# A change to a kernel

A Trainium2 kernel in raw Bass. Each change is traced through the code before it is run; then its result is given, and at the end why.

## The inputs

From the reference program:

~~~python
kernel_name = 'mk_decoder_preln_d1_seqx_r8_d90bc3'
~~~

The reference program's inputs, by name, type and shape:

~~~text
x: float32 [64, 64, 128]
ctx_1024: float32 [64, 64, 128]
L0_attn_W_DQ: float32 [128, 32]
L0_attn_b_DQ: float32 [32]
L0_attn_W_UQ: float32 [32, 1024]
L0_attn_b_UQ: float32 [1024]
L0_attn_W_DKV: float32 [128, 32]
L0_attn_b_DKV: float32 [32]
L0_attn_W_UK: float32 [32, 1024]
L0_attn_b_UK: float32 [1024]
L0_attn_W_UV: float32 [32, 1024]
L0_attn_b_UV: float32 [1024]
L0_attn_W_QR: float32 [32, 256]
L0_attn_b_QR: float32 [256]
L0_attn_W_KR: float32 [128, 32]
L0_attn_b_KR: float32 [32]
L0_attn_W_O: float32 [1024, 128]
L0_attn_b_O: float32 [128]
L0_xattn_Wg: float32 [128, 8]
L0_xattn_bg: float32 [8]
L0_xattn_W1: float32 [8, 128, 512]
L0_xattn_b1: float32 [8, 512]
L0_xattn_W2: float32 [8, 512, 128]
L0_xattn_b2: float32 [8, 128]
L0_ffn_gate_w: float32 [32, 128]
L0_ffn_gate_bias: float32 [32]
L0_ffn_w_gate: float32 [32, 64, 128]
L0_ffn_w_up: float32 [32, 64, 128]
L0_ffn_w_down: float32 [32, 128, 64]
L0_ffn_sh_gate: float32 [128, 128]
L0_ffn_sh_up: float32 [128, 128]
L0_ffn_sh_down: float32 [128, 128]
~~~

## The kernel

This version passes the check below. Parts that the changes do not touch are left out, as marked.

~~~python
import math
from contextlib import ExitStack
import concourse.bass as bass
from concourse import mybir
F32 = mybir.dt.float32
F32R = mybir.dt.float32r
ALU = mybir.AluOpType
ACT = mybir.ActivationFunctionType
AX = mybir.AxisListType
ds = bass.ds
P = 128
T, D = 4096, 128
NT = T // P
ST = 512
NS = T // ST
TPS = ST // P
S = 64
SPT = P // S
H, DK, DC, DR = 8, 128, 32, 32
QR = DC + 1
KV = DC + DR
KS = 3 * DC + 2
KLOW = slice(2 * DC, KS - 1)
E1, F1 = 8, 512
FB = F1 // P
NC1 = E1 * FB
E2, I2 = 32, 64
NP2 = E2 // 2
NC2 = NP2 + 1
GR, GE, TOPG = 8, 4, 4
NG = NC2 // 4 * 3 + 1
NP = 4
DEPTH = 6
RAWS = 5
SCALE2 = 2.5
EPS = 1e-5
SM_SCALE = 1.0 / math.sqrt(DK + DR)
HUGE = 1e30
LAG = (4, 3)
HLAG = (1, 1)
NB = (4, 6)
RB = 3
GATE_BANKS = ((0, 1, 4, 5), (0, 1))
SLOTS = (dict(accS=4, tp=6, x2=7, trstd=10, txn=13, txT_ps=15, txT=16, lg=17, sc=19,
              pstat=19, prstd=20, pxn=23, pxT_ps=25, pxT=26, fxl=27, chl=27, c_ps=28, cT=29),
         dict(accS=3, tp=4, x2=5, pstat=1, prstd=3, pxn=6, pxT_ps=8, pxT=9, fxl=10,
              rt_a=3, rt_b=5, rt_c=8, chl=11, c_ps=13, cT=14))
def since(p, buffers, chunks):
    if p >= buffers:
        return buffers
    before = max(q for q in range(chunks) if q % buffers == p % buffers)
    return p + chunks - before
class Chain:
    def __init__(self, eng, sem, per=0):
        self.eng, self.sem, self.per, self.base, self.k = eng, sem, per, 0, 0
    def round(self, j):
        self.base, self.k = j * self.per, 0
    def done(self, ins):
        self.k += 1
        ins.then_inc(self.sem, 1)
        self.eng.wait_ge(self.sem, self.base + self.k)
    def end(self):
        assert self.k == self.per, (self.k, self.per)
def decoder_kernel(nc, x, ctx_in, W_DQ, b_DQ, W_UQ, b_UQ, W_DKV, b_DKV, W_UK, b_UK, W_UV, b_UV, W_QR, b_QR,
                   W_KR, b_KR, W_O, b_O, Wg, bg, W1, b1, W2, b2, gate_w, gate_bias, w_gate, w_up, w_down,
                   sh_gate, sh_up, sh_down, out):
    def tiles(ap):
        return ap.rearrange("b s d -> (b s) d").rearrange("(t p) d -> p t d", p=P)
    def row(ap):
        return ap.rearrange("(o n) -> o n", o=1)
    def col(ap):
        return ap.rearrange("(n o) -> n o", o=1)
    x_v, out_v, ctx_v = tiles(x), tiles(out), tiles(ctx_in)
    with ExitStack() as stack:
        def allocator(st):
            return lambda name, shape, dt=F32: st.enter_context(nc.sbuf_tensor(name, shape, dt))
        sb = allocator(stack)
        bank = [stack.enter_context(nc.psum_tensor(f"bank{i}", [P, 512], F32)) for i in range(8)]
        x_all = sb("x_all", [P, NT, D])
        W1h, W1l = (sb(n, [P, NC1, P], F32R) for n in ("W1h", "W1l"))
        Gh, Gl = (sb(n, [P, NC2, P], F32R) for n in ("Gh", "Gl"))
        Uh, Ul = (sb(n, [P, NC2, P], F32R) for n in ("Uh", "Ul"))
        Dh, Dl = (sb(n, [P, NC2, P], F32R) for n in ("Dh", "Dl"))
        sel = sb("sel", [2 * E2, NP2, P], F32R)
        b2h, b2l = (sb(n, [2 * E2, D], F32R) for n in ("b2h", "b2l"))
        b1T = sb("b1T", [P, NC1])
        gwT = sb("gwT", [P, E2])
        gbias = sb("gbias", [P, E2])
        ident = sb("ident", [P, P])
        before = sb("before", [P, GR, GR])
        mhalf = sb("mhalf", [P, NT])
        meps = sb("meps", [P, TPS])
# ... lines 93 to 99 left out
        with ExitStack() as outer:
            sb = allocator(outer)
            GA = sb("GA", [P, H, KS], F32R)
            GB = sb("GB", [KV + 2, H, KS], F32R)
# ... lines 104 to 109 left out
            cqz = sb("cqz", [KS, 2, TPS, SPT, P], F32R)
            kvB = sb("kvB", [KV + 2, 2, ST], F32R)
            vh, vl = (sb(n, [P, 2, TPS * SPT, 2, 2, DC], F32R) for n in ("vh", "vl"))
            lgt, pick, pick2 = (sb(n, [P, NT, E1]) for n in ("lgt", "pick", "pick2"))
            best, key, wsum = (sb(n, [P, NT, 1]) for n in ("best", "key", "wsum"))
            rev = sb("rev", [P, E1])
            with ExitStack() as st:
# ... lines 117 to 121 left out
                wo_a = a("wo_a", [P, H, D])
                hq = a("hq", [P, H, KS])
                hk = a("hk", [P, H, QR])
                hv = a("hv", [P, H, 2, 2, DC])
                hvb = a("hvb", [P, H, 1])
                gt = a("gt", [P, H, KS])
                kbh, kbl = (w[:, :, 0:KS].bitcast(F32R) for w in (wq_a, wk_a))
                wdq_f, wkv_f = a("wdq_f", [P, 3 * DC]), a("wkv_f", [P, 2 * KV])
                sel_f = a("sel_f", [2 * E2, E2])
                b1f = a("b1f", [NC1, P])
                gwf = a("gwf", [E2, D])
                bo_row = a("bo_row", [1, D])
                brow, gbrow = a("brow", [1, E1]), a("gbrow", [1, E2])
                bgb = a("bgb", [P, E1])
                ones_r = a("ones_r", [1, P])
                wg_a = a("wg_a", [P, E1])
                cst = stage[:, :, :].rearrange("p b (t d) -> p b t d", t=TPS)
                cxT = (hq[:, :, :].rearrange("p h c -> p (h c)")[:, 0:ST],
                       hv[:, 0:4, :, :, :].rearrange("p h r j c -> p (h r j c)"))
                st6 = pick[:, :, 0:6]
            with ExitStack() as st:
                a = allocator(st)
                xn = a("xn", [P, TPS, D])
                mvs = a("mvs", [P, TPS, 2])
                xnh, xnl = (a(n, [P, ST], F32R) for n in ("xnh", "xnl"))
                kvS = a("kvS", [2 * KV, 2, ST], F32R)
                ckvD = a("ckvD", [DC, TPS * SPT, 2, S])
                kF = a("kF", [KS, 2, ST])
                kst = a("kst", [KS, 2, H, P], F32R)
                smax = a("smax", [P, NP, H, 1])
                sm = a("sm", [P, NP, H * S])
                rden = a("rden", [P, NP, H, 1])
                ph, pl = (a(n, [P, H * S], F32R) for n in ("ph", "pl"))
                uS = a("uS", [P, H // 2, P], F32R)
        with ExitStack() as st:
            a = allocator(st)
            W2h, W2l = (a(n, [P, NC1, D], F32R) for n in ("W2h", "W2l"))
            fxh, fxl = (a(n, [P, 2 * ST], F32R) for n in ("fxh", "fxl"))
            cT = a("cT", [2 * E2, 2 * ST], F32R)
            chl = a("chl", [P, TPS, 2 * E2], F32R)
            r_s = a("r_s", [P, RB, ST])
            t_s = a("t_s", [P, RB, ST])
            hidden1 = [a(n, [P, NB[0], ST], F32R) for n in ("hh", "hl")]
            accS = a("accS", [P, ST])
            st6p, st6t = (a(n, [P, TPS, 6]) for n in ("st6p", "st6t"))
            mvp, mvt = (a(n, [P, TPS, 2]) for n in ("mvp", "mvt"))
            xnp, xnt = (a(n, [P, TPS, D]) for n in ("xnp", "xnt"))
            xTt = a("xTt", [P, ST])
            sb_s, msk, rep = (a(n, [P, TPS, E2]) for n in ("sb_s", "msk", "rep"))
            pairs = a("pairs", [P, TPS * GR, 6])
            gsc = a("gsc", [P, TPS, GR])
            cmp1, cmp2 = (a(n, [P, TPS, GR, GR]) for n in ("cmp1", "cmp2"))
            grank = a("grank", [P, TPS, GR, 1])
            top8 = a("top8", [P, TPS, 8])
            csum = a("csum", [P, TPS, 1])
        def hidden(k, part, p):
            b = p % NB[k]
            if k == 0:
                return hidden1[part][:, b, :]
            return (W2h, W2l)[part][:, b * FB:(b + 1) * FB, :].rearrange("p b d -> p (b d)")
        def gate_bank(k, p):
            return bank[GATE_BANKS[k][p % len(GATE_BANKS[k])]]
        def sem(name):
            return stack.enter_context(nc.semaphore(name))
        s_small, s_b2in, s_xin, s_rsh = (sem(n) for n in ("small_in", "b2_in", "x_in", "raw_shared_in"))
        s_raw = [sem(f"raw_in{i}") for i in range(RAWS)]
        s_ctx = [sem(f"ctx_in{i}") for i in range(2)]
        s_stage = [sem(f"stage_in{i}") for i in range(2)]
        s_zero, s_consts, s_b2split, s_split = (sem(n) for n in ("b2_zeroed", "consts", "b2_split", "w12_split"))
        s_pchain, s_dchain = sem("pool_chain"), sem("dve_chain")
        s_stat, s_rstd1 = sem("ln1_stats"), sem("ln1_rstd")
        s_ctp, s_cxT, s_lg1, s_lgt, s_c1 = (
            sem(n) for n in ("ctx_transposed", "ctxT", "router1_logits", "router1_logits_read", "c1"))
        s_shift, s_exp1 = sem("router1_shifted"), sem("router1_exp")
        s_rows, s_rowsS = sem("rows_spread"), sem("rows_read")
        s_hps, s_hT, s_gps, s_G = (sem(n) for n in ("heads_transposed", "hT", "absorbed", "absorbed_read"))
        s_gt, s_gdup, s_kb, s_kbrow, s_gsplit, s_nlow = (
            sem(n) for n in ("gt", "gt_twice", "key_bias", "key_bias_rows", "attn_weights_split", "nov_low"))
        s_orow, s_ops, s_obias = sem("orow"), sem("orow_spread"), sem("obias")
        s_f2ps, s_f2h, s_f2l = sem("f2_transposed"), sem("f2_high"), sem("f2_low")
        A = {n: sem("at_" + n) for n in (
            "xn xb xnT_ps xnh xnl cq_ps cqh cq kv_ps kvh kv v_ps vh v k_ps kh kl kvB s_ps sm exp p pT_ps ph pl "
            "u_ps uh ul o_ps x1 mvs max sum rden").split()}
        F = [{n: sem(f"f{k}_{n}") for n in (
            "up gate bc act m1 t hh hl dn acc accS tp x2 pstat prstd pxn pxT_ps fxh fxl chl c_ps cT chain tchain "
            "tstat trstd txn txT_ps txT lg sc").split()} for k in (1, 2)]
        s_out = sem("out_done")
        N_SMALL = 16 * (4 + 3 + 1 + 2 + 3 + 4 + 2 + 6)
        NCH = (NC1, NC2)
        def f2_dst(g):
            if g < NG - 1:
                hi, lo = ((Gh, Gl), (Uh, Ul), (Dh, Dl))[g // 4]
                c = g % 4 * 4
                return [(hi[:, c:c + 4, :], lo[:, c:c + 4, :], slice(0, 4))]
            return [(hi[:, NP2:NC2, :], lo[:, NP2:NC2, :], slice(n, n + 1))
                    for n, (hi, lo) in enumerate(((Gh, Gl), (Uh, Ul), (Dh, Dl)))]
        def f2_bank(g):
            return bank[6 + g % 2][:, :].rearrange("p (a b) -> p a b", a=4)
        def apart(dve):
            dve.memset(spare[:, :], 0.0)
        def supertile(n, s):
            return (n - s) // TPS + s // TPS if isinstance(n, int) else pair_of[0] * 2 + s // TPS
        pair_of = [None]
        def tokens(ap, b):
            return ap.rearrange("p (k b s) -> p k b s", b=SPT, s=S)[:, :, b, :]
        def attention(eng, slot, head_stage, slot_rest, after=None, at_end=None, reads_head=False,
                      early_head=False):
            tiles = 2 * TPS
            mr_parity = lambda s: (1 + (s - 1) // TPS) % 2
            def body(j, first=False, last=False):
                pair_of[0] = j
                for s in range(tiles):
                    n = j * tiles + s
                    live = lambda n, back: not (first and s < back)
                    ahead = not (last and s >= TPS)
                    m = 2 * j + 1 + s // TPS
                    if reads_head:
                        stage, mr = (s - 1) % TPS, 2 * j + 1 + (s - 1) // TPS
                        has = not (first and s == 0) and not (last and s > TPS)
                        early = early_head and stage < TPS - 1
                        if has and early:
                            head_stage(mr, mr_parity(s), stage)
                        slot(n, s, live, None)
                        if has and not early:
                            head_stage(mr, mr_parity(s), stage)
                        slot_rest(n, s, live, None)
                    else:
                        m = m if ahead else None
                        slot(n, s, live, m)
                        if ahead and s % TPS < TPS - 1:
                            head_stage(m, (1 + s // TPS) % 2, s % TPS)
                        slot_rest(n, s, live, m if s % TPS == TPS - 1 else None)
                        if ahead and s % TPS == TPS - 1:
                            head_stage(m, (1 + s // TPS) % 2, s % TPS)
                    if after is not None and s % TPS == TPS - 2 and not last:
                        after(2 * j + 2 + s // TPS)
                    if at_end is not None and last and s > TPS:
                        at_end(s - tiles)
# ... lines 260 to 272 left out
            def load_ctx(i):
                sp.dma_start(cst[:, i % 2, :, :], ctx_v[:, i * TPS:(i + 1) * TPS, :]).then_inc(s_ctx[i % 2], 16)
            def load_raw(g):
                w, e = (w_gate, w_up, w_down)[g // 4], slice(g % 4 * 8, g % 4 * 8 + 8)
                if g < 8:
                    dst, src = raw[:, g % RAWS, :, :], w[e].rearrange("e i h -> (e i) h").rearrange(
                        "(j p) h -> p j h", p=P)
                else:
                    dst = raw[:, g % RAWS, :, :].rearrange("p b h -> p (b h)").rearrange("p (e i) -> p e i", e=8)
                    src = w[e].rearrange("e h i -> h e i")
                sp.dma_start(dst, src).then_inc(s_raw[g % RAWS], 16)
# ... lines 284 to 322 left out
        def _(pool):
            ch = Chain(pool, s_pchain)
            def split(high, low, src):
                ch.done(pool.tensor_scalar(high, src, 1.0, 0.0, ALU.mult, ALU.add))
                return pool.tensor_tensor(low, src, high.bitcast(F32), ALU.subtract)
# ... lines 328 to 340 left out
            pool.affine_select(out=before[:, :, :], in_=before[:, :, :], compare_op=ALU.is_gt, fill=0.0,
                               base=0, pattern=[[1, GR], [-1, GR]], channel_multiplier=0).then_inc(s_consts, 1)
            for z in (vh, vl):
                pool.memset(z[:, :, :, :, :, :].bitcast(F32), 0.0)
# ... lines 345 to 362 left out
            def split_w(n):
                pool.wait_ge(s_stage[n % 2], 16 * (n // 2 + 1))
                wh, wl = (W1h, W1l) if n < E1 else (W2h, W2l)
                c = n % E1 * FB
                split(wh[:, c:c + FB, :].rearrange("p b d -> p (b d)"), wl[:, c:c + FB, :].rearrange("p b d -> p (b d)"),
                      stage[:, n % 2, :]).then_inc(s_split, 1)
            pool.wait_ge(s_obias, 1)
            def add_obias(m):
                pool.wait_ge(A["xn"], m + 1)
                xs = x_all[:, ds(m * TPS, TPS), :]
                pool.tensor_tensor(xs, xs, obias[:, :].unsqueeze(1).to_broadcast([P, TPS, D]), ALU.add)\
                    .then_inc(A["xb"], 1)
                pool.wait_ge(A["xb"], m + 1)
            def low_keys(n, s, half):
                pool.wait_ge(A["kh"], 2 * n + half + 1)
                at = kst[KLOW, s % 2, 4 * half:4 * half + 4, :].rearrange("p h t -> p (h t)")
                pool.tensor_tensor(at, kF[KLOW, half, :], at.bitcast(F32), ALU.subtract).then_inc(A["kl"], 1)
                pool.wait_ge(A["kl"], 2 * n + half + 1)
            def copy_kv(m, q):
                pool.wait_ge(A["kvh"], m + 1)
                kv = kvS[0:KV, q, :].bitcast(F32)
                pool.tensor_tensor(kvB[0:KV, q, :], kv, one[0:KV, :].to_broadcast([KV, ST]), ALU.mult).then_inc(A["kvB"], 1)
                pool.wait_ge(A["kvB"], m + 1)
            def body(j, first=False, last=False):
                for s in range(2 * TPS):
                    if s % TPS == 0 and not (last and s == TPS):
                        add_obias(2 * j + 1 + s // TPS)
                    if s % TPS == 3 and not (last and s > TPS):
                        copy_kv(2 * j + 1 + s // TPS, (1 + s // TPS) % 2)
                    low_keys(j * 2 * TPS + s, s, 0)
                    if not (first and s < 2):
                        normalise_p(j * 2 * TPS + s - 2, s - 2)
                    low_keys(j * 2 * TPS + s, s, 1)
                    if first:
                        split_w(s)
                        pool.wait_ge(s_split, s + 1)
            def normalise_p(n, s):
                pool.wait_ge(A["rden"], n + 1)
                at = sm[:, s % NP, :].rearrange("p (h t) -> p h t", h=H)
                pool.tensor_tensor(at, at, rden[:, s % NP, :, :].to_broadcast([P, H, S]), ALU.mult)\
                    .then_inc(A["p"], 1)
                pool.wait_ge(A["p"], n + 1)
            add_obias(0)
            copy_kv(0, 0)
            body(0, first=True)
            with pool.Fori(1, NS // 2 - 1) as j:
                body(j)
            body(NS // 2 - 1, last=True)
            def rstd(f, stat, name, mv, j):
                pool.wait_ge(f[stat], j + 1)
                pool.tensor_tensor(mv[:, :, 1], mv[:, :, 1], meps[:, :], ALU.add).then_inc(f[name], 1)
                pool.wait_ge(f[name], 2 * j + 1)
                pool.tensor_tensor(mv[:, :, 1], mv[:, :, 1], mhalf[:, 0:TPS], ALU.pow).then_inc(f[name], 1)
            for n in range(NT - 2, NT):
                normalise_p(n, n)
            pool.wait_ge(s_c1, 1)
            for k in range(2):
                f, slots, chunks = F[k], SLOTS[k], NCH[k]
                def body(i, first=False, last=False):
                    for p in range(chunks):
                        if k == 0 and first and p % FB == 0:
                            split_w(E1 + p // FB)
                        if k == 0 and not first and p == slots["trstd"]:
                            rstd(f, "tstat", "trstd", mvt, i - 1)
                        if not last and p == slots["prstd"]:
                            rstd(f, "pstat", "prstd", mvp, i + 1)
                        pool.wait_ge(f["hh"], i * chunks + p + 1)
                        pool.tensor_tensor(hidden(k, 1, p), t_s[:, p % RB, :], hidden(k, 0, p).bitcast(F32),
                                           ALU.subtract).then_inc(f["hl"], 1)
                rstd(f, "pstat", "prstd", mvp, 0)
                body(0, first=True)
                with pool.Fori(1, NS - 1) as i:
                    body(i)
                body(NS - 1, last=True)
                if k == 0:
                    rstd(f, "tstat", "trstd", mvt, NS - 1)
        @block.scalar
        def _(act):
            def copy(dst, src):
                return act.activation(dst, src, ACT.Copy)
            for dst, b in ((wq_a, b_UQ), (wk_a, b_UK), (wv_a, b_UV)):
                act.dma_start(dst[DC:QR, :, :], b.rearrange("(o h k) -> o h k", o=1, h=H)).then_inc(s_small, 16)
            wkv_v = wkv_f[:, :].rearrange("p (r k) -> p r k", r=2)
            small = [(wdq_f[:, :].rearrange("p (r c) -> p r c", r=3), W_DQ.unsqueeze(1).to_broadcast([P, 3, DC])),
                     (wkv_v[:, :, 0:DC], W_DKV.unsqueeze(1).to_broadcast([P, 2, DC])),
                     (wkv_v[:, :, DC:KV], W_KR.unsqueeze(1).to_broadcast([P, 2, DR]))]
            small += [(bq[r * DC:(r + 1) * DC, :], col(b_DQ)) for r in range(3)]
            small += [(bkv[r * KV:r * KV + DC, :], col(b_DKV)) for r in range(2)]
            small += [(bkv[r * KV + DC:(r + 1) * KV, :], col(b_KR)) for r in range(2)]
            small += [(wqr_a[0:DC, :, DC:2 * DC], W_QR.rearrange("c (h r) -> c h r", h=H)),
                      (wqr_a[DC:QR, :, DC:2 * DC], b_QR.rearrange("(o h r) -> o h r", o=1, h=H)),
                      (wg_a[:, :], Wg), (bo_row[:, :], row(b_O)),
                      (brow[:, :], row(bg)), (gbrow[:, :], row(gate_bias)),
                      (b1f[:, :], b1.rearrange("e (b p) -> (e b) p", p=P)), (gwf[:, :], gate_w)]
            for dst, src in small:
                act.dma_start(dst, src).then_inc(s_small, 16)
            act.wait_ge(s_zero, 1)
            for half in range(2):
                act.dma_start(b2f[half * E2:half * E2 + 2 * E1:2, :], b2).then_inc(s_b2in, 16)
            act.wait_ge(s_rows, 1)
            copy(gbias[:, :], bank[7][:, 64:64 + E2])
            copy(bgb[:, :], bank[7][:, 128:128 + E1])
            copy(b1T[:, :], bank[6][:, 0:NC1])
            copy(gwT[:, :], bank[6][:, 128:128 + E2]).then_inc(s_rowsS, 1)
            heads = [bank[3 + n][:, 0:H * QR].rearrange("p (h c) -> p h c", h=H) for n in range(3)]
            act.wait_ge(s_hps, 1)
            copy(hq[:, :, 0:3 * DC].rearrange("p h (r c) -> p h r c", r=3),
                 heads[0][:, :, 0:DC].unsqueeze(2).to_broadcast([P, H, 3, DC]))
            copy(hq[:, :, 3 * DC:KS], heads[0][:, :, DC:QR].to_broadcast([P, H, 2])).then_inc(s_hT, 1)
            act.wait_ge(s_hps, 2)
            copy(hk[:, :, :], heads[1]).then_inc(s_hT, 1)
            act.wait_ge(s_hps, 3)
            act.wait_ge(s_consts, 8)
            for j in range(2):
                for r in range(2):
                    copy(hv[:, j:H:2, r, j, :], heads[2][:, j:H:2, 0:DC])
            copy(hvb[:, :, :], heads[2][:, :, DC:QR]).then_inc(s_hT, 1)
            act.wait_ge(s_gps, 1)
            for half in range(2):
                gp = bank[3 + half][0:QR, 0:4 * KS].rearrange("p (h c) -> p h c", h=4)
                hs = slice(4 * half, 4 * half + 4)
                copy(gt[0:DC, hs, :], gp[0:DC, :, :])
                copy(kbh[DC:QR, hs, :], gp[DC:QR, :, :])
            qr = bank[5][DC:2 * DC, 0:H * QR].rearrange("p (h c) -> p h c", h=H)
            copy(gt[DC:2 * DC, :, 0:3 * DC].rearrange("p h (r c) -> p h r c", r=3),
                 qr[:, :, 0:DC].unsqueeze(2).to_broadcast([DC, H, 3, DC]))
            copy(gt[DC:2 * DC, :, 3 * DC:KS], qr[:, :, DC:QR].to_broadcast([DC, H, 2])).then_inc(s_gt, 1)
            act.wait_ge(s_gps, 2)
            copy(Novh[:, :, :], bank[7][:, :].rearrange("p (k d) -> p k d", k=H // 2)).then_inc(s_G, 1)
            for i in range(NS):
                act.wait_ge(s_ctp, i + 1)
                copy(cxT[i % 2], bank[i % 2][:, :]).then_inc(s_cxT, 1)
            act.wait_ge(s_ops, 1)
            copy(obias[:, :], bank[6][:, 384:384 + D]).then_inc(s_obias, 1)
            def head_stage(m, q, stage):
                if stage == 0:
                    act.wait_ge(A["xnT_ps"], m + 1)
                    copy(xnh[:, :], bank[1][:, :]).then_inc(A["xnh"], 1)
                if stage == 1:
                    act.wait_ge(A["cq_ps"], m + 1)
                    for b in range(SPT):
                        ins = act.activation(cqz[0:3 * DC, q, :, b, b * S:(b + 1) * S],
                                             tokens(bank[1][0:3 * DC, :], b), ACT.Identity, bias=bq[:, :])
                    ins.then_inc(A["cqh"], 1)
                if stage == 2:
                    act.wait_ge(A["kv_ps"], m + 1)
                    act.activation(kvS[:, q, :], bank[1][:, :], ACT.Identity, bias=bkv[:, :])
                    act.activation(ckvD[:, :, :, :], bank[1][0:DC, :].rearrange("p (b s) -> p b s", s=S).unsqueeze(2)
                                   .to_broadcast([DC, TPS * SPT, 2, S]), ACT.Identity, bias=bkv[0:DC, :])\
                        .then_inc(A["kvh"], 1)
                if stage == 3:
                    act.wait_ge(A["v_ps"], m + 1)
                    vp = bank[5][:, 0:TPS * SPT * DC].rearrange("p (b c) -> p b c", c=DC)
                    for j in range(2):
                        at = slice(j * S, (j + 1) * S)
                        ins = copy(vh[at, q, :, :, j, :], vp[at, :, :].unsqueeze(2).to_broadcast(
                            [S, TPS * SPT, 2, DC]))
                    ins.then_inc(A["vh"], 1)
            def slot(n, s, live, m):
                if live(n, 5):
                    act.wait_ge(A["u_ps"], n - 5 + 1)
                    copy(uS[:, :, :], bank[7][:, :].rearrange("p (k t) -> p k t", t=P)).then_inc(A["uh"], 1)
                if live(n, 2):
                    act.wait_ge(A["sm"], n - 2 + 1)
                    at = sm[:, (s - 2) % NP, :]
                    act.activation(at, at, ACT.Exp, scale=SM_SCALE).then_inc(A["exp"], 1)
            def slot_rest(n, s, live, m):
                if live(n, 4):
                    act.wait_ge(A["pT_ps"], n - 4 + 1)
                    copy(ph[:, :], bank[6][:, :]).then_inc(A["ph"], 1)
                if live(n, 0):
                    for half in range(2):
                        act.wait_ge(A["k_ps"], 2 * n + half + 1)
                        copy(kst[:, s % 2, 4 * half:4 * half + 4, :].rearrange("p h t -> p (h t)"),
                             bank[2 + half][0:KS, :])
                        if live(n, 1):
                            act.wait_ge(A["kl"], 2 * (n - 1) + half + 1)
                        copy(kF[KLOW, half, :], bank[2 + half][KLOW, :]).then_inc(A["kh"], 1)
            for stage_ in range(4):
                head_stage(0, 0, stage_)
            def router1_exp(k):
                if k == 0:
                    act.wait_ge(s_shift, 1)
                    act.activation(lgt[:, :, :], lgt[:, :, :], ACT.Exp).then_inc(s_exp1, 1)
            attention(act, slot, head_stage, slot_rest, at_end=router1_exp, reads_head=True, early_head=True)
            for k in range(2):
                f, slots, chunks = F[k], SLOTS[k], NCH[k]
                def prep_x(j):
                    act.wait_ge(f["pxT_ps"], j + 1)
                    copy(fxh[:, ds((j % 2) * ST, ST)], bank[7][:, :]).then_inc(f["fxh"], 1)
                def prep_c(j):
                    act.wait_ge(f["c_ps"], j + 1)
                    copy(cT[:, ds((j % 2) * ST, ST)], bank[7][0:2 * E2, :]).then_inc(f["cT"], 1)
                def acc_out(j):
                    if k == 0:
                        act.wait_ge(f["acc"], j + 1)
                    else:
                        act.wait_ge(f["dn"], (j + 1) * chunks)
                    copy(accS[:, :], bank[6][:, :]).then_inc(f["accS"], 1)
                def tail_x(j):
                    act.wait_ge(f["txT_ps"], j + 1)
                    copy(xTt[:, :], bank[7][:, :]).then_inc(f["txT"], 1)
                def tail_sc(j):
                    act.wait_ge(f["lg"], j + 1)
                    act.activation(scores[:, ds(j * TPS, TPS), :],
                                   bank[7][:, 0:TPS * E2].rearrange("p (t e) -> p t e", t=TPS),
                                   ACT.Sigmoid).then_inc(f["sc"], 1)
                def high(n, p, wrapped):
                    act.wait_ge(f["t"], n + 1)
                    if p >= NB[k] or wrapped:
                        act.wait_ge(f["dn"], n - since(p, NB[k], chunks) + 1)
                    copy(hidden(k, 0, p), t_s[:, p % RB, :]).then_inc(f["hh"], 1)
                def body(i, first=False, last=False):
                    for p in range(chunks):
                        n = i * chunks + p
                        if not first and p == slots["accS"]:
                            acc_out(i - 1)
                        if k == 0 and not first and p == slots["txT"]:
                            tail_x(i - 1)
                        if k == 0 and not first and p == slots["sc"]:
                            tail_sc(i - 1)
                        if not last and p == slots["pxT"]:
                            prep_x(i + 1)
                        if not last and p == slots["cT"]:
                            prep_c(i + 1)
                        act.wait_ge(f["gate"], n + 1)
                        if not first or p >= RB:
                            act.wait_ge(f["t"], n - since(p, RB, chunks) + 1)
                        if k == 0:
                            act.activation(r_s[:, p % RB, :], gate_bank(k, p)[:, :], ACT.Relu, bias=b1T[:, p:p + 1])\
                                .then_inc(f["act"], 1)
                        else:
                            act.activation(r_s[:, p % RB, :], gate_bank(k, p)[:, :], ACT.Silu)\
                                .then_inc(f["act"], 1)
                        if p >= HLAG[k]:
                            high(n - HLAG[k], p - HLAG[k], not first)
                        elif not first:
                            high(n - HLAG[k], p - HLAG[k] + chunks, True)
                prep_x(0)
                prep_c(0)
                body(0, first=True)
                with act.Fori(1, NS - 1) as i:
                    body(i)
                body(NS - 1, last=True)
                for p in range(chunks - HLAG[k], chunks):
                    high((NS - 1) * chunks + p, p, True)
                acc_out(NS - 1)
                if k == 0:
                    tail_x(NS - 1)
                    tail_sc(NS - 1)
        @block.vector
        def _(dve):
            tt, ts = dve.tensor_tensor, dve.tensor_scalar
            ch = Chain(dve, s_dchain)
            ch.done(dve.memset(cqz[:, :, :, :, :].bitcast(F32), 0.0))
            for b in range(SPT):
                for q in range(2):
                    dve.memset(cqz[3 * DC:KS, q, :, b, b * S:(b + 1) * S].bitcast(F32), 1.0)
            dve.memset(kvB[KV:KV + 2, :, :].bitcast(F32), 1.0)
            for g in range(NG):
                dve.wait_ge(s_f2ps, g + 1)
                for hi, lo, part in f2_dst(g):
                    ins = dve.tensor_copy(hi, f2_bank(g)[:, part, :])
                ins.then_inc(s_f2h, 1)
                dve.wait_ge(s_f2h, g + 1)
                for hi, lo, part in f2_dst(g):
                    ins = tt(lo, f2_bank(g)[:, part, :], hi.bitcast(F32), ALU.subtract)
                ins.then_inc(s_f2l, 1)
            for t in range(NT):
                if t == 0:
                    dve.wait_ge(s_xin, 16 * 2)
                ins = dve.bn_stats(st6[:, t, :], x_all[:, t, :])
            ch.done(ins)
# ... lines 636 to 654 left out
            def first_of(dst, values, top, k):
                ch.done(dve.tensor_reduce(top[:, :, :], values, AX.X, ALU.max))
                ch.done(tt(dst[:, :, :], values, top[:, :, :].to_broadcast([P, NT, E1]), ALU.is_equal))
                ch.done(tt(dst[:, :, :], dst[:, :, :], rev_b, ALU.mult))
                ch.done(dve.tensor_reduce(k[:, :, :], dst[:, :, :], AX.X, ALU.max))
                ch.done(tt(dst[:, :, :], dst[:, :, :], k[:, :, :].to_broadcast([P, NT, E1]), ALU.is_equal))
# ... lines 661 to 675 left out
            def router1_weights():
                dve.wait_ge(s_exp1, 1)
                ch.done(tt(pick[:, :, :], lgt[:, :, :], pick[:, :, :], ALU.mult))
                ch.done(dve.tensor_reduce(wsum[:, :, :], pick[:, :, :], AX.X, ALU.add))
                ch.done(dve.reciprocal(wsum[:, :, :], wsum[:, :, :]))
                ch.done(tt(pick[:, :, :], pick[:, :, :], wsum[:, :, :].to_broadcast([P, NT, E1]), ALU.mult))
                dve.tensor_copy(c1[:, :, :].rearrange("p t (e q) -> p (t e) q", q=2),
                                pick[:, :, :].rearrange("p t e -> p (t e)").unsqueeze(2)
                                .to_broadcast([P, NT * E1, 2])).then_inc(s_c1, 1)
# ... lines 685 to 688 left out
            def normalise1(m):
                dve.tensor_copy(mvs[:, :, :], mv1[:, ds(m * TPS, TPS), :]).then_inc(A["mvs"], 1)
                dve.wait_ge(A["mvs"], m + 1)
                for t in range(TPS):
                    ins = ts(xn[:, t, :].unsqueeze(1), x_all[:, ds(m * TPS + t, 1), :], mvs[:, t, 0:1], mvs[:, t, 1:2],
                             ALU.subtract, ALU.mult)
                ins.then_inc(A["xn"], 1)
# ... lines 696 to 758 left out
            for k in range(2):
                f, slots, chunks = F[k], SLOTS[k], NCH[k]
                pc = Chain(dve, f["chain"], (2, 20)[k])
                tc = Chain(dve, f["tchain"], 1)
                def stats(j, st_buf, mv, chain, out_name):
                    for t in range(TPS):
                        ins = dve.bn_stats(st_buf[:, t, :], x_all[:, ds(j * TPS + t, 1), :].rearrange("p a d -> p (a d)"))
                    chain.done(ins)
                    apart(dve)
                    for t in range(TPS):
                        ins = dve.bn_aggr(mv[:, t, :], st_buf[:, t, :])
                    ins.then_inc(f[out_name], 1)
                def normalise(j, dst, mv, rstd, out_name):
                    dve.wait_ge(f[rstd], 2 * (j + 1))
                    for t in range(TPS):
                        ins = ts(dst[:, t, :].unsqueeze(1), x_all[:, ds(j * TPS + t, 1), :], mv[:, t, 0:1],
                                 mv[:, t, 1:2], ALU.subtract, ALU.mult)
                    ins.then_inc(f[out_name], 1)
                def low_x(j):
                    dve.wait_ge(f["fxh"], j + 1)
                    at = ds((j % 2) * ST, ST)
                    tt(fxl[:, at], bank[7][:, :], fxh[:, at].bitcast(F32), ALU.subtract).then_inc(f["fxl"], 1)
                def residual(j):
                    dve.wait_ge(f["tp"], j + 1)
                    xs = x_all[:, ds(j * TPS, TPS), :]
                    tt(xs, xs, bank[7][:, :].rearrange("p (t d) -> p t d", t=TPS), ALU.add).then_inc(f["x2"], 1)
                def split_c1(j):
                    cj = c1[:, ds(j * TPS, TPS), :]
                    pc.done(dve.tensor_copy(chl[:, :, 0:2 * E1], cj))
                    tt(chl[:, :, E2:E2 + 2 * E1], cj, chl[:, :, 0:2 * E1].bitcast(F32), ALU.subtract)\
                        .then_inc(f["chl"], 1)
                def route_groups(j):
                    pc.done(tt(sb_s[:, :, :], scores[:, ds(j * TPS, TPS), :],
                               gbias[:, :].unsqueeze(1).to_broadcast([P, TPS, E2]), ALU.add))
                    v = sb_s[:, :, :].rearrange("p t (g e) -> p (t g) e", e=GE)
                    tt(pairs[:, :, 0:3], v[:, :, 0:3], v[:, :, 1:4], ALU.add)
                    tt(pairs[:, :, 3:5], v[:, :, 0:2], v[:, :, 2:4], ALU.add)
                    pc.done(tt(pairs[:, :, 5:6], v[:, :, 0:1], v[:, :, 3:4], ALU.add))
                    pc.done(dve.tensor_reduce(gsc[:, :, :].rearrange("p t g -> p (t g)"), pairs[:, :, :], AX.X, ALU.max))
                def route_rank(j):
                    other = gsc[:, :, :].unsqueeze(2).to_broadcast([P, TPS, GR, GR])
                    own = gsc[:, :, :].unsqueeze(3).to_broadcast([P, TPS, GR, GR])
                    tt(cmp1[:, :, :, :], other, own, ALU.is_gt)
                    pc.done(tt(cmp2[:, :, :, :], other, own, ALU.is_equal))
                    pc.done(tt(cmp2[:, :, :, :], cmp2[:, :, :, :],
                               before[:, :, :].unsqueeze(1).to_broadcast([P, TPS, GR, GR]), ALU.mult))
                    pc.done(tt(cmp1[:, :, :, :], cmp1[:, :, :, :], cmp2[:, :, :, :], ALU.add))
                    pc.done(dve.tensor_reduce(grank[:, :, :, :], cmp1[:, :, :, :], AX.X, ALU.add))
                    pc.done(ts(grank[:, :, :, :], grank[:, :, :, :], float(TOPG), None, ALU.is_lt))
                def route_experts(j):
                    pc.done(tt(msk[:, :, :].rearrange("p t (g e) -> p (t g) e", e=GE),
                               sb_s[:, :, :].rearrange("p t (g e) -> p (t g) e", e=GE),
                               grank[:, :, :, :].rearrange("p t g o -> p (t g) o").to_broadcast([P, TPS * GR, GE]),
                               ALU.mult))
                    apart(dve)
# ... lines 814 to 821 left out
                def route_weights(j):
                    pc.done(tt(rep[:, :, :], rep[:, :, :], scores[:, ds(j * TPS, TPS), :], ALU.mult))
                    pc.done(dve.tensor_reduce(csum[:, :, :], rep[:, :, :], AX.X, ALU.add))
                    pc.done(ts(csum[:, :, :], csum[:, :, :], 1e-20, None, ALU.add))
                    pc.done(dve.reciprocal(csum[:, :, :], csum[:, :, :]))
                    pc.done(ts(csum[:, :, :], csum[:, :, :], SCALE2, None, ALU.mult))
                    pc.done(tt(rep[:, :, :], rep[:, :, :], csum[:, :, :].to_broadcast([P, TPS, E2]), ALU.mult))
                    pc.done(dve.tensor_copy(chl[:, :, 0:E2], rep[:, :, :]))
                    tt(chl[:, :, E2:2 * E2], rep[:, :, :], chl[:, :, 0:E2].bitcast(F32), ALU.subtract)\
                        .then_inc(f["chl"], 1)
                def prep_step(p, j):
                    if p == slots["pstat"]:
                        pc.round(j)
                        stats(j, st6p, mvp, pc, "pstat")
                    if k == 1 and p == slots["rt_a"]:
                        route_groups(j)
                    if k == 1 and p == slots["rt_b"]:
                        route_rank(j)
                    if p == slots["pxn"]:
                        normalise(j, xnp, mvp, "prstd", "pxn")
                    if k == 1 and p == slots["rt_c"]:
                        route_experts(j)
                    if p == slots["fxl"]:
                        low_x(j)
                    if p == slots["chl"]:
                        if k == 0:
                            split_c1(j)
                        else:
                            route_weights(j)
                        pc.end()
                def tail_step(p, j):
                    if p == slots["x2"]:
                        residual(j)
                        if k == 0:
                            tc.round(j)
                            dve.wait_ge(f["x2"], j + 1)
                            apart(dve)
                            stats(j, st6t, mvt, tc, "tstat")
                    if k == 0 and p == slots["txn"]:
                        normalise(j, xnt, mvt, "trstd", "txn")
                def body(i, first=False, last=False):
                    for p in range(chunks):
                        n = i * chunks + p
                        if not first:
                            tail_step(p, i - 1)
                        if not last:
                            prep_step(p, i + 1)
                        wrapped = not first or p >= RB
                        r, t = r_s[:, p % RB, :], t_s[:, p % RB, :]
                        dve.wait_ge(f["act"], n + 1)
                        if k == 0:
                            if p % FB == 0:
                                dve.wait_ge(f["bc"], i * E1 + p // FB + 1)
                            if wrapped:
                                dve.wait_ge(f["hl"], n - since(p, RB, chunks) + 1)
                            tt(t, r, bank[2 + p // FB % 2][:, :], ALU.mult).then_inc(f["t"], 1)
                            continue
                        dve.wait_ge(f["up"], n + 1)
                        if p < NP2:
                            tt(r, r, bank[4 + p % 2][:, :], ALU.mult).then_inc(f["m1"], 1)
                            dve.wait_ge(f["m1"], i * NP2 + p + 1)
                            dve.wait_ge(f["bc"], i * NP2 + p + 1)
                        if wrapped:
                            dve.wait_ge(f["hl"], n - since(p, RB, chunks) + 1)
                        other = bank[2 + p % 2] if p < NP2 else bank[4 + p % 2]
                        tt(t, r, other[:, :], ALU.mult).then_inc(f["t"], 1)
                for p in range(chunks):
                    prep_step(p, 0)
                body(0, first=True)
                with dve.Fori(1, NS - 1) as i:
                    body(i)
                body(NS - 1, last=True)
                for p in range(chunks):
                    tail_step(p, NS - 1)
        @block.tensor
        def _(pe):
            mm = pe.matmul
            def transpose(dst, src):
                n = src.shape[0]
                return pe.transpose(dst, src, ident[0:n, 0:n])
            pe.wait_ge(s_consts, 8)
            for g in range(NG):
                if g < NG - 1:
                    pe.wait_ge(s_raw[g % RAWS], 16 * (g // RAWS + 1))
                else:
                    pe.wait_ge(s_rsh, 16 * 3)
                if g >= 2:
                    pe.wait_ge(s_f2l, g - 1)
                if g < NG - 1:
                    for c in range(4):
                        ins = transpose(f2_bank(g)[:, c, :], raw[:, g % RAWS, c, :])
                else:
                    for c in range(3):
                        ins = transpose(f2_bank(g)[:, c, :], rsh[:, c, :])
                ins.then_inc(s_f2ps, 1)
            pe.wait_ge(s_small, N_SMALL)
            pe.wait_ge(s_f2l, NG)
            for at, r in ((64, gbrow), (128, brow)):
                mm(bank[7][:, at:at + r.shape[1]], ones_r[:, :], r[:, :], start=True, stop=True)
            transpose(bank[6][:, 0:NC1], b1f[:, :])
            transpose(bank[6][:, 128:128 + E2], gwf[:, :]).then_inc(s_rows, 1)
            for n, w in enumerate((wq_a, wk_a, wv_a)):
                for h in range(H):
                    ins = transpose(bank[3 + n][:, h * QR:(h + 1) * QR], w[:, h, :])
                ins.then_inc(s_hps, 1)
            pe.wait_ge(s_hT, 3)
            for h in range(H):
                mm(bank[3 + h // 4][0:QR, h % 4 * KS:(h % 4 + 1) * KS], hk[:, h, :], hq[:, h, :], start=True, stop=True)
# ... lines 930 to 939 left out
            def context(i):
                pe.wait_ge(s_ctx[i % 2], 16 * (i // 2 + 1))
                if i >= 2:
                    pe.wait_ge(s_cxT, i - 1)
                for t in range(TPS):
                    ins = transpose(bank[i % 2][:, t * P:(t + 1) * P], cst[:, i % 2, t, :])
                ins.then_inc(s_ctp, 1)
# ... lines 947 to 964 left out
            def three(dst, wh, wl, xh, xl, start=True, stop=True):
                mm(dst, wh, xh, start=start, stop=False)
                mm(dst, wh, xl, start=False, stop=False)
                return mm(dst, wl, xh, start=False, stop=stop)
# ... lines 969 to 1040 left out
            for k in range(2):
                f, slots, chunks, lag = F[k], SLOTS[k], NCH[k], LAG[k]
                def up_product(i, p, first):
                    n = i * chunks + p
                    at = ds((i % 2) * ST, ST)
                    xh, xl = fxh[:, at], fxl[:, at]
                    if p == 0:
                        pe.wait_ge(f["fxl"], i + 1)
                        pe.wait_ge(f["cT"], i + 1)
                    banks = len(GATE_BANKS[k])
                    if not first or p >= banks:
                        pe.wait_ge(f["act"], n - since(p, banks, chunks) + 1)
                    wrapped = not first or p >= 2
                    if k == 0 and p % FB == 0 and (not first or p >= 2 * FB):
                        pe.wait_ge(f["t"], n - FB)
                    gh, gl = (W1h, W1l) if k == 0 else (Gh, Gl)
                    three(gate_bank(k, p)[:, :], gh[:, p, :], gl[:, p, :], xh, xl).then_inc(f["gate"], 1)
                    if wrapped and k == 1:
                        pe.wait_ge(f["t"], n - since(p, 2, chunks) + 1)
                    if k == 1:
                        three(bank[4 + p % 2][:, :], Uh[:, p, :], Ul[:, p, :], xh, xl).then_inc(f["up"], 1)
# ... lines 1062 to 1067 left out
                def down_product(j, p, first):
                    n = j * chunks + p
                    if k == 0 and first and p % FB == 0:
                        pe.wait_ge(s_split, E1 + p // FB + 1)
                    pe.wait_ge(f["hl"], n + 1)
                    if p == 0 and not first:
                        pe.wait_ge(f["accS"], j)
                    wh, wl = (W2h, W2l) if k == 0 else (Dh, Dl)
                    last = p == chunks - 1
                    ins = three(bank[6][:, :], wh[:, p, :], wl[:, p, :], hidden(k, 0, p), hidden(k, 1, p),
                                start=(p == 0), stop=(last and k == 1))
                    ins.then_inc(f["dn"], 1)
                    if last and k == 0:
                        c = cT[:, ds((j % 2) * ST, ST)]
                        mm(bank[6][:, :], b2h[:, :], c, start=False, stop=False)
                        mm(bank[6][:, :], b2l[:, :], c, start=False, stop=True).then_inc(f["acc"], 1)
                def to_tokens(j):
                    pe.wait_ge(f["accS"], j + 1)
                    for t in range(TPS):
                        ins = transpose(bank[7][:, t * P:(t + 1) * P], accS[:, t * P:(t + 1) * P])
                    ins.then_inc(f["tp"], 1)
                def tail_x(j):
                    pe.wait_ge(f["txn"], j + 1)
                    for t in range(TPS):
                        ins = transpose(bank[7][:, t * P:(t + 1) * P], xnt[:, t, :])
                    ins.then_inc(f["txT_ps"], 1)
                def tail_logits(j):
                    pe.wait_ge(f["txT"], j + 1)
                    for t in range(TPS):
                        ins = mm(bank[7][:, t * E2:(t + 1) * E2], xTt[:, t * P:(t + 1) * P], gwT[:, :],
                                 start=True, stop=True)
                    ins.then_inc(f["lg"], 1)
                def prep_x(j, after_tail):
                    pe.wait_ge(f["pxn"], j + 1)
                    if k == 0 and after_tail:
                        pe.wait_ge(f["sc"], j - 1)
                    for t in range(TPS):
                        ins = transpose(bank[7][:, t * P:(t + 1) * P], xnp[:, t, :])
                    ins.then_inc(f["pxT_ps"], 1)
                def wait_prep_c(j):
                    pe.wait_ge(f["fxl"], j + 1)
                    pe.wait_ge(f["chl"], j + 1)
                def prep_c(j):
                    for t in range(TPS):
                        ins = transpose(bank[7][0:2 * E2, t * P:(t + 1) * P], chl[:, t, :].bitcast(F32))
                    ins.then_inc(f["c_ps"], 1)
                def body(i, first=False, last=False):
                    for p in range(chunks):
                        if not first and p == slots["tp"]:
                            to_tokens(i - 1)
                        if k == 0 and not first and p == slots["txT_ps"]:
                            tail_x(i - 1)
                        if k == 0 and not first and p == slots["lg"]:
                            tail_logits(i - 1)
                        if not last and p == slots["pxT_ps"]:
                            prep_x(i + 1, not first)
                        if not last and p == slots["c_ps"]:
                            wait_prep_c(i + 1)
                        up_product(i, p, first)
                        if not last and p == slots["c_ps"]:
                            prep_c(i + 1)
                        if p >= lag:
                            down_product(i, p - lag, first)
                        elif not first:
                            down_product(i - 1, p - lag + chunks, False)
# ... lines 1133 to 1150 left out
_INS = ["x", "ctx_1024", "L0_attn_W_DQ", "L0_attn_b_DQ", "L0_attn_W_UQ", "L0_attn_b_UQ", "L0_attn_W_DKV",
# ... lines 1152 to 1155 left out
def kernel(**inputs):
# ... lines 1157 to 1161 left out
    for name in _INS:
        a = _np.ascontiguousarray(inputs[name])
        arrays[f"in_{name}"] = a
        args.append(nc.dram_tensor(f"in_{name}", a.shape, mybir.dt.from_np(a.dtype), kind="ExternalInput").ap())
    args.append(nc.dram_tensor("out_0", (64, 64, 128), F32, kind="ExternalOutput").ap())
# ... lines 1167 to 1170 left out
~~~

## The check

Each version is built for the chip and then run in the instruction-level simulator with its race detector on. The run must end, and the outputs must be finite and agree with the reference within bounds. A version can fail by a data race, a semaphore race, a deadlock, NaN or inf, wrong values, a read of memory that it has not written, or a refusal by the build. The simulator fills memory that was never written with NaN and refuses most reads of bytes that still belong to an earlier tile.

## Change 1, to the kernel above

~~~diff
--- before.py
+++ after.py
@@ -39,7 +39,7 @@
 LAG = (4, 3)
 HLAG = (1, 1)
 NB = (4, 6)
-RB = 3
+RB = (4, 3)
 GATE_BANKS = ((0, 1, 4, 5), (0, 1))
 SLOTS = (dict(accS=4, tp=6, x2=7, trstd=10, txn=13, txT_ps=15, txT=16, lg=17, sc=19,
               pstat=19, prstd=20, pxn=23, pxT_ps=25, pxT=26, fxl=27, chl=27, c_ps=28, cT=29),
@@ -159,18 +159,19 @@
             fxh, fxl = (a(n, [P, 2 * ST], F32R) for n in ("fxh", "fxl"))
             cT = a("cT", [2 * E2, 2 * ST], F32R)
             chl = a("chl", [P, TPS, 2 * E2], F32R)
-            r_s = a("r_s", [P, RB, ST])
-            t_s = a("t_s", [P, RB, ST])
+            r_s = a("r_s", [P, RB[0], ST])
+            t_s = a("t_s", [P, RB[0], ST])
             hidden1 = [a(n, [P, NB[0], ST], F32R) for n in ("hh", "hl")]
             accS = a("accS", [P, ST])
             st6p, st6t = (a(n, [P, TPS, 6]) for n in ("st6p", "st6t"))
             mvp, mvt = (a(n, [P, TPS, 2]) for n in ("mvp", "mvt"))
             xnp, xnt = (a(n, [P, TPS, D]) for n in ("xnp", "xnt"))
-            xTt = a("xTt", [P, ST])
+            xTt = accS
             sb_s, msk, rep = (a(n, [P, TPS, E2]) for n in ("sb_s", "msk", "rep"))
             pairs = a("pairs", [P, TPS * GR, 6])
             gsc = a("gsc", [P, TPS, GR])
-            cmp1, cmp2 = (a(n, [P, TPS, GR, GR]) for n in ("cmp1", "cmp2"))
+            cmp1, cmp2 = (xnt[:, 2 * n:2 * n + 2, :].rearrange("p t d -> p (t d)").rearrange(
+                "p (t g k) -> p t g k", t=TPS, g=GR) for n in range(2))
             grank = a("grank", [P, TPS, GR, 1])
             top8 = a("top8", [P, TPS, 8])
             csum = a("csum", [P, TPS, 1])
@@ -427,7 +428,7 @@
                         if not last and p == slots["prstd"]:
                             rstd(f, "pstat", "prstd", mvp, i + 1)
                         pool.wait_ge(f["hh"], i * chunks + p + 1)
-                        pool.tensor_tensor(hidden(k, 1, p), t_s[:, p % RB, :], hidden(k, 0, p).bitcast(F32),
+                        pool.tensor_tensor(hidden(k, 1, p), t_s[:, p % RB[k], :], hidden(k, 0, p).bitcast(F32),
                                            ALU.subtract).then_inc(f["hl"], 1)
                 rstd(f, "pstat", "prstd", mvp, 0)
                 body(0, first=True)
@@ -571,7 +572,7 @@
                     act.wait_ge(f["t"], n + 1)
                     if p >= NB[k] or wrapped:
                         act.wait_ge(f["dn"], n - since(p, NB[k], chunks) + 1)
-                    copy(hidden(k, 0, p), t_s[:, p % RB, :]).then_inc(f["hh"], 1)
+                    copy(hidden(k, 0, p), t_s[:, p % RB[k], :]).then_inc(f["hh"], 1)
                 def body(i, first=False, last=False):
                     for p in range(chunks):
                         n = i * chunks + p
@@ -586,13 +587,13 @@
                         if not last and p == slots["cT"]:
                             prep_c(i + 1)
                         act.wait_ge(f["gate"], n + 1)
-                        if not first or p >= RB:
-                            act.wait_ge(f["t"], n - since(p, RB, chunks) + 1)
+                        if not first or p >= RB[k]:
+                            act.wait_ge(f["t"], n - since(p, RB[k], chunks) + 1)
                         if k == 0:
-                            act.activation(r_s[:, p % RB, :], gate_bank(k, p)[:, :], ACT.Relu, bias=b1T[:, p:p + 1])\
+                            act.activation(r_s[:, p % RB[k], :], gate_bank(k, p)[:, :], ACT.Relu, bias=b1T[:, p:p + 1])\
                                 .then_inc(f["act"], 1)
                         else:
-                            act.activation(r_s[:, p % RB, :], gate_bank(k, p)[:, :], ACT.Silu)\
+                            act.activation(r_s[:, p % RB[k], :], gate_bank(k, p)[:, :], ACT.Silu)\
                                 .then_inc(f["act"], 1)
                         if p >= HLAG[k]:
                             high(n - HLAG[k], p - HLAG[k], not first)
@@ -866,14 +867,14 @@
                             tail_step(p, i - 1)
                         if not last:
                             prep_step(p, i + 1)
-                        wrapped = not first or p >= RB
-                        r, t = r_s[:, p % RB, :], t_s[:, p % RB, :]
+                        wrapped = not first or p >= RB[k]
+                        r, t = r_s[:, p % RB[k], :], t_s[:, p % RB[k], :]
                         dve.wait_ge(f["act"], n + 1)
                         if k == 0:
                             if p % FB == 0:
                                 dve.wait_ge(f["bc"], i * E1 + p // FB + 1)
                             if wrapped:
-                                dve.wait_ge(f["hl"], n - since(p, RB, chunks) + 1)
+                                dve.wait_ge(f["hl"], n - since(p, RB[k], chunks) + 1)
                             tt(t, r, bank[2 + p // FB % 2][:, :], ALU.mult).then_inc(f["t"], 1)
                             continue
                         dve.wait_ge(f["up"], n + 1)
@@ -882,7 +883,7 @@
                             dve.wait_ge(f["m1"], i * NP2 + p + 1)
                             dve.wait_ge(f["bc"], i * NP2 + p + 1)
                         if wrapped:
-                            dve.wait_ge(f["hl"], n - since(p, RB, chunks) + 1)
+                            dve.wait_ge(f["hl"], n - since(p, RB[k], chunks) + 1)
                         other = bank[2 + p % 2] if p < NP2 else bank[4 + p % 2]
                         tt(t, r, other[:, :], ALU.mult).then_inc(f["t"], 1)
                 for p in range(chunks):
~~~

### Trace

1. The hunks, in order.
- `RB = (4, 3)`: the ring depth of `r_s` and `t_s` becomes per layer.
- Allocation: `r_s`, `t_s` become `[P, 4, ST]`; `xTt` becomes another name for `accS`; `cmp1`, `cmp2` become views of `xnt[:, 0:2, :]` and `xnt[:, 2:4, :]`.
- Pool body: `t_s[:, p % RB[k], :]` read for `hl`.
- ACT `high`: the same index on the read of `t_s`.
- ACT body: `r_s` slot and the wait on `f["t"]` use `RB[k]`.
- DVE body, two hunks: slots of `r` and `t`, `wrapped`, and the wait on `f["hl"]` use `RB[k]`.

2. Space. Two rings grow by one slot of 512*4 = 2048 B, so +4096 B. `xTt` frees 2048 B. `cmp1` and `cmp2` free 2 * 4*8*8*4 = 2048 B. The net is 0 B per partition in this scope.

3. Shapes. `xnt` is `[P, 4, 128]`; a slice of two t is 256 elements, and `(t g k)` with t=4, g=8 gives k=8, again 256. The two views are disjoint and contiguous. F32 is kept. The DVE operands stay in SBUF on all 128 partitions from partition 0, which is legal.

4. Ring of `r_s`, k=0, chunks=32. `since(p, 4, 32)`: for p >= 4 it returns 4; for p=1, `before` = 29 and the result is 1+32-29 = 4. ACT at n waits `t >= n-3`, so DVE has finished reading the slot of n-4. Trip i=0, p=3: no wait, slot 3 first used. Trip i=0, p=4: `t >= 1`. Trip i=7, p=31: n=255, `t >= 252`. DVE writes `t` only after reading `r`, so the slot is free.

5. Ring of `t_s`, k=0. DVE at n waits `hl >= n-3`. Pool's `hl` for n-4 follows `hh` for n-4, so ACT's read and Pool's read of that slot are both behind it. Can the deeper ring stall? ACT emits `high(n-1)` after `act(n)` and needs `t >= n`; DVE supplies that from `act >= n` and an older `hl`. For p >= 3 the distance grew from 3 to 4, which only loosens the waits there.

6. Ring in k=1: 3 slots of the 4 used, chunks=17. `since(0, 3, 17)`: `before` = 15, result 2; `since(1)`: 16, result 2; `since(2)`: 14, result 5. Writer and readers agree on `p % 3`. The fourth slot is unused.

7. Change of layer on the rings. ACT's first `r_s` writes in k=1 have no ring wait on `f["t"]` for p < 3, but ACT has run `high` for n=255 with `t >= 256`, so DVE's reads are done. DVE's first `t_s` writes in k=1 hit slots 0, 1, 2, last read by Pool at n=252, 253, 254. DVE's own ring wait reached only `hl >= 252`. Is n=252 to 254 open? `residual(7)` waits `tp >= 8`; PE's `to_tokens(7)` waits `accS >= 8`; ACT waits `acc >= 8`; PE's last down product waited `hl >= 256`. That chain closes it.

8. `xTt = accS`, k=0. ACT writes `accS` for j at slot 4 of trip j+1; PE reads it in `to_tokens` at slot 6; ACT overwrites it through `xTt` at slot 16 after `pe.wait`-side work: `act.wait_ge(f["txT_ps"], j + 1)`. PE's `txT_ps` needs `txn`, which needs `trstd`, `tstat`, `x2` and `tp >= j+1`. The old read is finished. PE then reads `xTt` in `tail_logits`, giving `lg`; ACT waits `lg >= j+1` in `tail_sc` at slot 19, before the next `acc_out` at slot 4. For j=7 ACT runs `acc_out(7)`, `tail_x(7)`, `tail_sc(7)`, then enters k=1 having waited `lg >= 8`. So k=1's first `accS` write is ordered too.

9. `cmp1`, `cmp2` over `xnt` inside k=1. No k=1 line uses `xnt` otherwise: `txn` steps carry `k == 0`. Reads and writes of both views are DVE only, with `pc.done` between dependent steps. The first `cmp1` write is not followed by its own wait, but the `cmp2` result behind it passes through `pc.done`, and its reader comes two chained operations later. The write to `cmp2` and the read of `before` are as they were.

10. Now the change of layer on `xnt`. Last k=0 writer: DVE, in `for p in range(chunks): tail_step(p, NS - 1)` at p=13, `normalise(7, xnt, mvt, "trstd", "txn")`, which raises `txn` to 8. Last reader: PE `tail_x(7)`, which waits `txn >= 8` and runs four transposes `transpose(bank[7][...], xnt[:, t, :])`, then raises `txT_ps` to 8. Only ACT waits on `txT_ps`.

11. What does DVE do next? p=14 to 31 of the tail loop do nothing. Then k=1, `prep_step(p, 0)`:
- p=1: `pc.round(0)`, `bn_stats` with `pc.done`, `apart`, `bn_aggr` raising `pstat`. The only wait is on DVE's own `chain`.
- p=3: `route_groups(0)`, `chain` waits only.
- p=5: `route_rank(0)`: `tt(cmp1, other, own, ALU.is_gt)` writes `xnt[:, 0:2, :]`, then `cmp2` writes `xnt[:, 2:4, :]`.
- p=6: `normalise` waits `prstd`, the first wait on another engine, and it comes after those writes. That one comes from Pool, which waited only for `pstat`.

12. Is there an indirect order? DVE's last foreign waits before p=5 are `tp >= 8` and `trstd >= 16` in the tail. Both precede `txn = 8`, hence precede PE's `tail_x(7)`. No later value from PE or ACT reaches DVE: `fxh` of k=1 is waited at p=10, `act` in the body. No omitted block lies on this path; the ones in `route_experts` belong to p=8. So the PE reads of `xnt` and the DVE writes of `cmp1`/`cmp2` are unordered on every schedule. Per the Trainium skill the engines have their own streams and are ordered only by semaphores, so the intervening DVE work is no guard.

13. Could the `scores` read in `route_groups(0)` hide an order? It reads tile 0, written by ACT at `sc` 1, covered by DVE's `act` waits in the k=0 bodies. It does not reach `txT_ps` 8. Before this change `cmp1` and `cmp2` had their own bytes, so this order was not needed.

14. Weighing. Ring depth, space, shapes and the `accS` alias close. The open pair is PE's `tail_x(7)` read of `xnt` against DVE's first `route_rank(0)` writes. Actual timing may well let the transposes finish first, so values could be right, but the missing order remains for the race detector. No deadlock or earlier fault was found. The forecast is a data race at the start of the second layer.

Verdict before the run: it fails with a data race (chance of passing: 7 in 100).

### Result

The version failed with a data race.

~~~text
RaceCondition: Single-core race (core 0)
WRITE(xnt) without proper synchronization with prior op READ(xnt) which is PE instruction #3241, but this WRITE is only synchronized with PE instructions through #3240.
Prior Instruction I-7444 :  PE Matmult wait:S[f1_txn]>=8 out=[dt.float32@bank7_set:[[512, 128], [1, 128]]] in=[dt.float32@ident_set:[[128, 128], [1, 128]], dt.float32@xnt_set:[[512, 128], [1, 128]]] start_tensor_calc=True stop_tensor_calc=True is_transpose=True tile_size=(128, 128) tile_position=(0, 0) 
Current Instruction I-4175 : DVE TensorTensor wait:S[f2_chain]>=4 out=[dt.float32@xnt_set:[[512, 128], [1, 256]]] in=[dt.float32@gsc_set:[[32, 128], [8, 4], [0, 8], [1, 8]], dt.float32@gsc_set:[[32, 128], [1, 32], [0, 8]]] op=AluOpType.is_gt 
~~~

## Trying a fix

Steps 10 to 12 found it: PE #3241, waiting on `f1_txn` >= 8, is a transpose of `tail_x(7)`; the DVE `is_gt` after `f2_chain` >= 4 writes `cmp1`. `cmp1`, now aliasing `xnt`, needs a DVE wait for layer one's `txT_ps` to reach `NS`.

~~~diff
--- before.py
+++ after.py
@@ -888,4 +888,6 @@
                         tt(t, r, other[:, :], ALU.mult).then_inc(f["t"], 1)
                 for p in range(chunks):
+                    if k == 1 and p == slots["rt_b"]:
+                        dve.wait_ge(F[0]["txT_ps"], NS)
                     prep_step(p, 0)
                 body(0, first=True)
~~~

The last of the four transposes raises `txT_ps` to 8, so the wait covers all reads of `xnt` before either view is written; later `route_rank` calls follow it in DVE order. PE needs only `txn` >= 8 and earlier work from DVE, all issued before the wait, so no cycle forms. No bytes are added. The remaining risk is a hidden fault in the `accS` alias or the deeper rings, whose orders appear closed. Chance of passing: 92 in 100.

The patched version passed the check.

The run confirms that the race is gone and that no other fault was hidden behind it; the patched version was not run on a chip. The patch cures the fault. It gives up the overlap of the transposes that read `xnt` with `route_rank(0)` and with the DVE steps queued behind it, such as `normalise(0)` and `route_experts(0)`; `stats(0)` and `route_groups(0)` stay free, which a wait before the prep loop would not allow. The deeper ring and all three aliases stay.

## Why change 1 failed

A write needs a semaphore path from an earlier read of the same bytes on another engine, and a wait satisfied before that read began gives none; the code and the message decide this. Separate bytes for `cmp1` and `cmp2` protected these lines before.

A chip is exposed too: the Trainium skill's architecture page calls unsynchronised access by independent engines a real hazard. Whether the DVE work in between usually hides it is not run.

The trace in hindsight. The forecast was right, and by the real cause; steps 10 to 12 decided it. The space sum (+4096, -2048, -2048), the ring distances 4, 4, 2, 2, 5 and the `hl >= 252` bound recount correctly. The patched version keeps the deeper ring and the `accS` alias, so its pass supports the closures of steps 4 to 8 in the simulator. The tail calls of PE after its body are left out; the transpose in the message confirms that `tail_x(7)` stands there. The try's claim that no cycle forms rests partly on those left-out lines; the patched run ended, which bears it out.

To carry over. When scratch of a later phase is laid over a buffer of an earlier one, trace the last reader on each other engine in the earlier phase to the first write of the later phase, and require a semaphore path to that writer; a wait that came before the buffer was last filled does not serve.
